# A change to a kernel

A Trainium2 kernel in raw Bass. Each change is traced through the code before it is run; then its result is given, and at the end why.

## The inputs

The reference program's inputs, by name, type and shape:

~~~text
x: float32 [16, 512, 384]
adj: float32 [16, 512, 512]
L0_gnn_Wq: float32 [384, 384]
L0_gnn_Wk: float32 [384, 384]
L0_gnn_Wv: float32 [384, 384]
L0_gnn_bv: float32 [384]
L0_gnn_Wo: float32 [384, 384]
L0_gnn_bo: float32 [384]
L1_gnn_Wq: float32 [384, 384]
L1_gnn_bq: float32 [384]
L1_gnn_Wk: float32 [384, 384]
L1_gnn_bk: float32 [384]
L1_gnn_Wv: float32 [384, 384]
L1_gnn_bv: float32 [384]
L1_gnn_beta: float32 []
~~~

## The kernel

This version passes the check below. Parts that the changes do not touch are left out, as marked.

~~~python
from contextlib import ExitStack
import concourse.bass as bass
from concourse import mybir
F32 = mybir.dt.float32
F32R = mybir.dt.float32r
ALU = mybir.AluOpType
ACT = mybir.ActivationFunctionType
P = 128
B, N, D, H = 16, 512, 384, 12
HD = D // H
GH = P // HD
G = H // GH
C = N // P
HALF = N // 2
BLOCKS = 2 * G
PAIRS = GH * BLOCKS
AHEAD = 3
STACK = 3 * HD
RING = 3
MASKED = -9000000000000000.0
LN_EPS = 1e-5
BIG = 3.0e38
# ... lines 23 to 52 stand in the diff
        self.layer, self.graph = layer, graph
    def before(self):
        if self.layer and isinstance(self.graph, int) and self.graph == 0:
            return Unit(0, B - 1)
        return Unit(self.layer, self.graph - 1)
class Signal:
    def __init__(self, sem, layer0, layer1=None):
        self.sem = sem
        self.per = (layer0, layer0 if layer1 is None else layer1)
    def at(self, unit, count):
        return unit.graph * self.per[unit.layer] + (unit.layer * B * self.per[0] + count)
    def begun(self, unit, count):
        value = self.at(unit, count)
        return not isinstance(value, int) or value > 0
# ... lines 67 to 69 left out
def two_layer_graph_attention(nc, x, adj, wq0, wk0, wv0, bv0, wo0, bo0,
                              wq1, bq1, wk1, bk1, wv1, bv1, beta, out):
    with ExitStack() as ctx:
        def sb(name, shape, dt=F32):
            return ctx.enter_context(nc.sbuf_tensor(name, [P] + shape, dt))
        def signal(name, layer0=1, layer1=None):
# ... lines 76 to 82 stand in the diff
        wo_lo = sb("wo_lo", [G, D], F32R)
        bq_col = sb("bq_col", [G])
        bk_col = sb("bk_col", [G])
        bv_row = sb("bv_row", [2, D])
# ... lines 87 to 93 stand in the diff
        att = x_in
# ... lines 95 to 107 stand in the diff
        zero_row = sb("zero_row", [2, GH])
        rinv = sb("rinv", [C, H])
        oT = sb("oT", [G, N])
        stats = sb("stats", [C, 6])
        mean_var = sb("mean_var", [C, 2])
# ... lines 113 to 115 left out
        ps_t = ctx.enter_context(nc.psum_tensor("ps_t", [P, TBANKS, C, P], F32))
        ps_o = ctx.enter_context(nc.psum_tensor("ps_o", [P, N], F32))
        ps_jobs = ctx.enter_context(nc.psum_tensor("ps_jobs", [P, 2, N], F32))
        setup_loaded = signal("setup_loaded")
        setup_pool = signal("setup_pool")
# ... lines 121 to 127 stand in the diff
        stacked = [signal(f"stacked{h}", 3 * DMA) for h in range(H)]
        scored = signal("scored", 2 * PAIRS)
        maxed = signal("maxed", 2 * PAIRS)
        expd = signal("expd", 2 * PAIRS)
        turned = signal("turned", 2 * PAIRS)
        turned_out_act = signal("turned_out_act", sum(ON_ACT))
        turned_out_dve = signal("turned_out_dve", 2 * PAIRS - sum(ON_ACT))
        o_ready, o_out = signal("o_ready", BLOCKS), signal("o_out", BLOCKS)
# ... lines 136 to 138 left out
        summed = signal("summed", C)
# ... lines 140 to 142 left out
        bias_masked = signal("bias_masked", 0, 2)
        bias_out = signal("bias_out", 2)
# ... lines 145 to 149 left out
        v_placed = signal("v_placed", G)
        bo_added = signal("bo_added", 1, 0)
        waits_carried = signal("waits_carried")
        def nodes(t, unit):
            return t[unit.graph].rearrange("(c p) d -> p c d", p=P)
# ... lines 155 to 172 stand in the diff
                body(Unit(0, graph), Unit(0, graph - 1), Unit(0, graph + 1))
            body(Unit(0, B - 1), Unit(0, B - 2), Unit(1, 0))
            body(Unit(1, 0), Unit(0, B - 1), Unit(1, 1))
            with eng.Fori(1, B - 1) as graph:
                body(Unit(1, graph), Unit(1, graph - 1), Unit(1, graph + 1))
            body(Unit(1, B - 1), Unit(1, B - 2), None)
        LAST = Unit(1, B - 1)
        weights = [(wq0, 0), (wk0, 1), (wv0, 2), (wo0, None), (wq1, 0), (wk1, 1), (wv1, 2)]
        scale = {0: float(D) ** -0.5, 4: float(HD) ** -0.5}
        block = ctx.enter_context(nc.Block())
        @block.sync
        def _(sp):
# ... lines 185 to 195 stand in the diff
                    sp.wait_ge(v_placed.sem, v_placed.at(own, G))
                if post is not None and post.layer == 0:
                    sp.wait_ge(job_ready["b"].sem, job_ready["b"].at(post, C))
                sp.dma_start(x_in[:], nodes(source, unit)).then_inc(xin_loaded.sem, DMA)
            def load_xres(unit):
                sp.dma_start(x_res[:], nodes(x1 if unit.layer else x, unit)).then_inc(xres_loaded.sem, DMA)
            def store(post):
                sp.wait_ge(normed.sem, normed.at(post, 1))
                target = out if post.layer else x1
                sp.dma_start(nodes(target, post), x_res[:]).then_inc(stored.sem, DMA)
                sp.wait_ge(stored.sem, stored.at(post, DMA))
            def stack_group(unit, g):
                sp.wait_ge(job_out["q"].sem, job_out["q"].at(unit, g + 1))
                sp.wait_ge(job_out["k"].sem, job_out["k"].at(unit, g + 1))
                for h in range(GH):
                    for row, (first, step) in enumerate(((1, 1), (0, 2), (1, 2))):
                        sp.dma_start(stack[HD * row:HD * row + HD, GH * g + h].bitcast(F32),
                                     qk[HD * h:HD * h + HD, first:first + step + 1:step, :].bitcast(F32))\
                            .then_inc(stacked[GH * g + h].sem, DMA)
# ... lines 215 to 236 stand in the diff
            sp.dma_start(bv_row[:, 0, :], bv0.partition_broadcast(P)).then_inc(setup_loaded.sem, DMA)
            sp.dma_start(bv_row[:, 1, :], bv1.partition_broadcast(P)).then_inc(setup_loaded.sem, DMA)
            sp.dma_start(bo_row[:], bo0.partition_broadcast(P)).then_inc(setup_loaded.sem, DMA)
            sp.dma_start(beta_col[:], beta.partition_broadcast(P)).then_inc(setup_loaded.sem, DMA)
            sp.dma_start(bq_col[:], bq1.rearrange("(g p) -> p g", p=P),
# ... lines 242 to 254 stand in the diff
        def _(pool):
            pool.memset(ident[:], 0.0).then_inc(setup_pool.sem, 1)
            pool.memset(pow_col[:], -0.5).then_inc(setup_pool.sem, 1)
            pool.wait_ge(setup_pool.sem, 2)
            pool.affine_select(out=ident[:], in_=ident[:], compare_op=ALU.not_equal, fill=1.0, base=0,
                               pattern=[[-1, P]], channel_multiplier=1).then_inc(setup_pool.sem, 1)
            def post_stage(post):
                if post.layer == 0:
                    pool.wait_ge(xres_loaded.sem, xres_loaded.at(post, DMA))
# ... lines 264 to 267 left out
            def place_values(unit, g):
# ... lines 269 to 272 left out
                cols = slice(P * g, P * g + P)
# ... lines 274 to 282 left out
                    place_values(nxt, 1)
            pool.wait_ge(setup_loaded.sem, 6 * DMA)
            place_values(Unit(0, 0), 0)
            place_values(Unit(0, 0), 1)
            units(pool, unit)
# ... lines 288 to 307 stand in the diff
                    if i == 0:
                        pe.wait_ge(xin_loaded.sem, xin_loaded.at(unit, DMA))
                    for c in range(C):
                        mm = pe.transpose(ps_job[:, P * c:P * c + P], x_in[:, c, P * i:P * i + P], ident[:])
                elif kind in "qk":
                    m = "qk".index(kind)
# ... lines 314 to 323 stand in the diff
                    for g in range(G):
                        mm = pe.transpose(ps_job[:, P * g:P * g + P], oT[:, g, P * i:P * i + P], ident[:])
                elif kind == "b":
                    pe.wait_ge(job_out["n"].sem, job_out["n"].at(unit, i + 1))
                    for g in range(G):
                        mm = pe.transpose(ps_job[:, P * g:P * g + P], att[:, i, P * g:P * g + P], ident[:])
                elif kind == "w":
# ... lines 331 to 348 stand in the diff
                if half == 0 and c == 0:
                    pe.wait_ge(stacked[head].sem, stacked[head].at(unit, 3 * DMA))
                if maxed.begun(unit, 2 * p + c - 1):
                    pe.wait_ge(maxed.sem, maxed.at(unit, 2 * p + c - 1))
                q0 = P * (2 * half + c)
                pe.matmul(ps_s[:, c, :], stack[0:STACK, head, 0, q0:q0 + P],
                          stack[0:STACK, head, 1, :], start=True, stop=True).then_inc(scored.sem, 1)
            def turn(unit, p, c):
                t = 2 * p + c
                out_of_bank, count = turned_out(t - TBANKS)
                if out_of_bank.begun(unit, count):
                    pe.wait_ge(out_of_bank.sem, out_of_bank.at(unit, count))
                pe.wait_ge(expd.sem, expd.at(unit, t + 1))
# ... lines 362 to 408 stand in the diff
                m = weights[i][1]
                act.wait_ge(w_loaded.sem, DMA * (i + 1))
# ... lines 411 to 419 stand in the diff
                if kind == "v":
                    if v_placed.begun(unit, 0):
                        act.wait_ge(v_placed.sem, v_placed.at(unit, 0))
# ... lines 423 to 429 stand in the diff
                    before, g = (unit, i - 1) if i else (unit.before(), G - 1)
                    for head in range(GH * g, GH * g + GH):
                        if stacked[head].begun(before, 3 * DMA):
                            act.wait_ge(stacked[head].sem, stacked[head].at(before, 3 * DMA))
                to = {"x": xT_hi[:, i, :], "q": q_hi, "k": k_hi}[kind]
                if kind in "qk" and unit.layer:
                    col = (bq_col if kind == "q" else bk_col)[:, i:i + 1]
                    done = act.activation(to, ps_job, ACT.Identity, bias=col)
                else:
                    done = act.activation(to, ps_job, ACT.Copy)
                done.then_inc(job_hi[kind].sem, 1)
            def exponentials(unit, p, c):
                b, _, _, h = place(p)
                if p % GH == 0 and c == 0:
                    if inverted.begun(unit, b - RING + 1):
                        act.wait_ge(inverted.sem, inverted.at(unit, b - RING + 1))
                act.wait_ge(maxed.sem, maxed.at(unit, 2 * p + c + 1))
                act.activation(probs[:, p % SLOTS, c, :], minus_s[:, p % SLOTS, c, :], ACT.Exp,
                               bias=minus_max[:, b % RING, c, h:h + 1], scale=-1.0,
                               accum_out=sums[:, b % RING, c, h:h + 1]).then_inc(expd.sem, 1)
            def turned_copy(unit, t):
                b, _, _, h = place(t // 2)
                c = t % 2
                if o_ready.begun(unit, b - 1):
                    act.wait_ge(o_ready.sem, o_ready.at(unit, b - 1))
                act.wait_ge(turned.sem, turned.at(unit, t + 1))
                act.activation(probsT[:, b % 2, h, :, P * c:P * c + P], ps_t[:, t % TBANKS],
                               ACT.Copy).then_inc(turned_out_act.sem, 1)
            def o_copy(unit, b):
                g, half = b // 2, b % 2
                act.wait_ge(o_ready.sem, o_ready.at(unit, b + 1))
                if g == 0:
                    if job_ready["n"].begun(unit.before(), 2 * half + 2):
                        act.wait_ge(job_ready["n"].sem, job_ready["n"].at(unit.before(), 2 * half + 2))
# ... lines 464 to 495 stand in the diff
        def _(dve):
            def carry_wait():
                dve.sem_inc(waits_carried.sem, 1)
            def split_weight(i):
                m = weights[i][1]
# ... lines 501 to 519 stand in the diff
                if p % GH == 0 and g == 0 and c == 0:
                    dve.wait_ge(bias_out.sem, bias_out.at(unit, half + 1))
                dve.wait_ge(scored.sem, scored.at(unit, 2 * p + c + 1))
                carry_wait()
                dve.tensor_tensor_reduce(minus_s[:, p % SLOTS, c, :], ps_s[:, c, :], bias[:, 2 * half + c, :],
                                         -1.0, BIG, ALU.add, ALU.min,
                                         minus_max[:, b % RING, c, h:h + 1]).then_inc(maxed.sem, 1)
            def invert(unit, b):
                g, half = b // 2, b % 2
                to = rinv[:, 2 * half:2 * half + 2, GH * g:GH * g + GH]
                dve.wait_ge(expd.sem, expd.at(unit, 2 * GH * (b + 1)))
                s, m = sums[:, b % RING], minus_max[:, b % RING]
                if unit.layer:
                    dve.reciprocal(to, s).then_inc(inverted.sem, 1)
                    return
                dve.reciprocal(to, s).then_inc(inverting.sem, 1)
                dve.tensor_scalar(zero_row[:], s, float(N), None, ALU.is_equal).then_inc(inverting.sem, 1)
                dve.wait_ge(inverting.sem, inverting.at(unit, 4 * b + 2))
                dve.scalar_tensor_tensor(zero_row[:], m, 0.0, zero_row[:], ALU.is_equal,
                                         ALU.mult).then_inc(inverting.sem, 1)
                dve.wait_ge(inverting.sem, inverting.at(unit, 4 * b + 3))
                dve.tensor_scalar(zero_row[:], zero_row[:], -1.0, 1.0, ALU.mult, ALU.add).then_inc(inverting.sem, 1)
                dve.wait_ge(inverting.sem, inverting.at(unit, 4 * b + 4))
                dve.tensor_tensor(to, to, zero_row[:], ALU.mult).then_inc(inverted.sem, 1)
            def turned_copy(unit, t):
                b, _, _, h = place(t // 2)
                c = t % 2
                if o_ready.begun(unit, b - 1):
                    dve.wait_ge(o_ready.sem, o_ready.at(unit, b - 1))
                dve.wait_ge(turned.sem, turned.at(unit, t + 1))
                dve.tensor_copy(probsT[:, b % 2, h, :, P * c:P * c + P],
                                ps_t[:, t % TBANKS]).then_inc(turned_out_dve.sem, 1)
# ... lines 552 to 568 stand in the diff
                    else:
                        done = dve.tensor_tensor(lo, ps_job, hi.bitcast(F32), ALU.subtract)
                    done.then_inc(job_out[kind].sem, 1)
                    return
                dve.wait_ge(job_ready[kind].sem, job_ready[kind].at(unit, i + 1))
                if kind == "n":
                    if i == 0 and unit.layer == 0:
# ... lines 576 to 582 stand in the diff
                                      ALU.mult).then_inc(job_out["n"].sem, 1)
                    if unit.layer:
                        if i == 0:
                            dve.wait_ge(xres_loaded.sem, xres_loaded.at(unit, DMA))
                        dve.wait_ge(job_out["n"].sem, job_out["n"].at(unit, i + 1))
                        dve.tensor_tensor(x_res[:, i, :], to, x_res[:, i, :],
                                          ALU.add).then_inc(summed.sem, 1)
# ... lines 590 to 596 left out
            def layer_norm_mean(unit):
                for c in range(C):
                    if c == 0:
                        dve.wait_ge(stats_out.sem, stats_out.at(unit, C))
                        carry_wait()
                    dve.bn_aggr(mean_var[:, c, :], stats[:, c, :]).then_inc(mean_out.sem, 1)
                dve.wait_ge(mean_out.sem, mean_out.at(unit, C))
                dve.tensor_scalar(var_eps[:], mean_var[:, :, 1], LN_EPS, None, ALU.add).then_inc(var_out.sem, 1)
            def layer_norm(unit):
                dve.wait_ge(rstd_out.sem, rstd_out.at(unit, 1))
                for c in range(C):
                    done = dve.tensor_scalar(x_res[:, c, :], x_res[:, c, :], mean_var[:, c, 0:1], rstd[:, c:c + 1],
# ... lines 609 to 654 stand in the diff
                job(*todo)
            layer_norm_mean(LAST)
            layer_norm(LAST)
_INS = ["x", "adj", "L0_gnn_Wq", "L0_gnn_Wk", "L0_gnn_Wv", "L0_gnn_bv", "L0_gnn_Wo", "L0_gnn_bo",
        "L1_gnn_Wq", "L1_gnn_bq", "L1_gnn_Wk", "L1_gnn_bk", "L1_gnn_Wv", "L1_gnn_bv", "L1_gnn_beta"]
_TRANSPOSED = ("L0_gnn_Wq", "L0_gnn_Wk", "L0_gnn_Wv", "L0_gnn_Wo")
def kernel(**inputs):
# ... lines 662 to 667 left out
    for name in _INS:
# ... lines 669 to 673 left out
        args.append(nc.dram_tensor(f"in_{name}_dram", a.shape, _mybir.dt.from_np(a.dtype), kind="ExternalInput").ap())
# ... lines 675 to 678 left out
~~~

## The check

Each version is built for the chip and then run in the instruction-level simulator with its race detector on. The run must end, and the outputs must be finite and agree with the reference within bounds. A version can fail by a data race, a semaphore race, a deadlock, NaN or inf, wrong values, a read of memory that it has not written, or a refusal by the build. The simulator fills memory that was never written with NaN and refuses most reads of bytes that still belong to an earlier tile.

## Change 1, to the kernel above

~~~diff
--- before.py
+++ after.py
@@ -23,30 +23,29 @@
 DMA = 16
 SLOTS = AHEAD + 1
 TBANKS = 3
-WHOLE = (0, 1)
-FIRST, SECOND = (0, 2), (1, 2)
-STEPS = (
-    {0: [("q", "own", 1, WHOLE)], 2: [("k", "own", 1, WHOLE)],
-     3: [("n", "post", 0, WHOLE), ("q", "own", 2, WHOLE)], 4: [("n", "post", 1, WHOLE), ("k", "own", 2, WHOLE)],
-     6: [("n", "post", 2, WHOLE), ("b", "post", 0, WHOLE)], 7: [("n", "post", 3, WHOLE), ("b", "post", 1, WHOLE)],
-     8: [("b", "post", 2, WHOLE), ("w", "post", 0, WHOLE)], 10: [("b", "post", 3, WHOLE), ("w", "post", 1, WHOLE)],
-     11: [("w", "post", 2, WHOLE)], 12: [("w", "post", 3, WHOLE), ("x", "next", 0, WHOLE)],
-     14: [("x", "next", 1, WHOLE), ("x", "next", 2, WHOLE)], 16: [("q", "next", 0, WHOLE)],
-     18: [("k", "next", 0, WHOLE)], 19: [("v", "next", 0, WHOLE)], 20: [("v", "next", 1, WHOLE)],
-     22: [("v", "next", 2, WHOLE)], 23: [("v", "next", 3, WHOLE)]},
-    {0: [("q", "own", 1, WHOLE)], 2: [("k", "own", 1, WHOLE)],
-     3: [("n", "post", 0, WHOLE), ("q", "own", 2, FIRST)], 4: [("n", "post", 1, WHOLE), ("q", "own", 2, SECOND)],
-     6: [("n", "post", 2, WHOLE), ("k", "own", 2, FIRST)], 7: [("n", "post", 3, WHOLE), ("k", "own", 2, SECOND)],
-     8: [("x", "next", 0, WHOLE)], 10: [("x", "next", 1, WHOLE)], 11: [("x", "next", 2, WHOLE)],
-     14: [("q", "next", 0, FIRST)], 15: [("q", "next", 0, SECOND)], 16: [("k", "next", 0, FIRST)],
-     18: [("k", "next", 0, SECOND)], 19: [("v", "next", 0, WHOLE)], 20: [("v", "next", 1, WHOLE)],
-     22: [("v", "next", 2, WHOLE)], 23: [("v", "next", 3, WHOLE)]},
+SLOTS_OF_UNIT = 2 * PAIRS
+PARTS = {"x": 1, "q": 2, "k": 2, "v": 2, "n": 1, "b": 1, "w": 2}
+SCHEDULES = (
+    [("n", "post", 0, 6), ("n", "post", 1, 7), ("n", "post", 2, 8), ("n", "post", 3, 9),
+     ("b", "post", 0, 10), ("b", "post", 1, 11), ("q", "own", 2, 12), ("b", "post", 2, 14),
+     ("k", "own", 2, 15), ("b", "post", 3, 17), ("w", "post", 0, 18), ("w", "post", 1, 20),
+     ("w", "post", 2, 22), ("w", "post", 3, 24), ("x", "next", 0, 26), ("x", "next", 1, 27),
+     ("x", "next", 2, 28), ("q", "next", 0, 30), ("k", "next", 0, 32), ("v", "next", 0, 34),
+     ("v", "next", 1, 36), ("v", "next", 2, 38), ("v", "next", 3, 40), ("q", "next", 1, 43),
+     ("k", "next", 1, 45)],
+    [("n", "post", 0, 6), ("n", "post", 1, 8), ("n", "post", 2, 10), ("n", "post", 3, 11),
+     ("q", "own", 2, 13), ("k", "own", 2, 15), ("x", "next", 0, 20), ("x", "next", 1, 22),
+     ("x", "next", 2, 24), ("q", "next", 0, 29), ("k", "next", 0, 31), ("v", "next", 0, 34),
+     ("v", "next", 1, 36), ("v", "next", 2, 38), ("v", "next", 3, 40), ("q", "next", 1, 43),
+     ("k", "next", 1, 45)],
 )
-FIRST_JOBS = [("x", 0), ("x", 1), ("x", 2), ("q", 0), ("k", 0), ("v", 0), ("v", 1), ("v", 2), ("v", 3)]
-def banks(jobs):
-    order = list(dict.fromkeys(jobs))
-    return {j: (len(order) - n) % 2 for n, j in enumerate(order)}
-BANK = [banks([j[:3] for step in steps.values() for j in step]) for steps in STEPS]
+FIRST_JOBS = [("x", 0), ("x", 1), ("x", 2), ("q", 0), ("k", 0), ("v", 0), ("v", 1), ("v", 2), ("v", 3),
+              ("q", 1), ("k", 1)]
+WEIGHT_SLOTS = (18, 24, 30)
+BIAS_SLOTS = (34, 44)
+NORM_SLOT = (27, 13)
+def bank(order, n):
+    return (len(order) - n) % 2
 ON_ACT = [t % 8 not in (1, 4, 6) for t in range(2 * PAIRS)]
 class Unit:
     def __init__(self, layer, graph):
@@ -76,7 +75,9 @@
             return Signal(ctx.enter_context(nc.semaphore(name)), layer0, layer1)
         x1 = nc.dram_tensor("x1_scratch", [B, N, D], F32, kind="Internal").ap()
         ident = sb("ident", [P])
-        w_raw = sb("w_raw", [G, D])
+        raw = sb("raw", [G * D])
+        w_raw = raw[:].rearrange("p (t n) -> p t n", t=G)
+        adj_raw = raw[:, 0:2 * N].rearrange("p (c n) -> p c n", c=2)
         w_hi = sb("w_hi", [3, G, D], F32R)
         w_lo = sb("w_lo", [3, G, D], F32R)
         wo_hi = sb("wo_hi", [G, D], F32R)
@@ -87,7 +88,6 @@
         bo_row = sb("bo_row", [D])
         beta_col = sb("beta_col", [1])
         pow_col = sb("pow_col", [C])
-        adj_raw = sb("adj_raw", [C, N])
         bias = sb("bias", [C, N])
         x_in = sb("x_in", [C, D])
         v_new = x_in
@@ -95,13 +95,15 @@
         x_res = sb("x_res", [C, D])
         xT_hi = sb("xT_hi", [G, N], F32R)
         xT_lo = sb("xT_lo", [G, N], F32R)
+        attT_hi = sb("attT_hi", [G, N], F32R)
+        attT_lo = sb("attT_lo", [G, N], F32R)
         qk = sb("qk", [4, N], F32R)
         q_lo, q_hi, k_hi, k_lo = (qk[:, i, :] for i in range(4))
         stack = sb("stack", [H, 2, N], F32R)
         v_sb = sb("v_sb", [G, C, P])
         minus_s = sb("minus_s", [SLOTS, 2, N])
         probs = minus_s
-        row_tmp = sb("row_tmp", [2, D])
+        row_tmp = sb("row_tmp", [D])
         probsT = sb("probsT", [2, GH, C, HALF])
         minus_max = sb("minus_max", [RING, 2, GH])
         sums = sb("sums", [RING, 2, GH])
@@ -121,7 +123,7 @@
         setup_scaled = signal("setup_scaled")
         w_loaded = signal("w_loaded")
         w_hi_out, w_lo_out = signal("w_hi_out"), signal("w_lo_out")
-        raw_loaded = [signal(f"raw_loaded{i}", DMA) for i in range(2)]
+        raw_loaded = signal("raw_loaded", 2 * DMA)
         xin_loaded = signal("xin_loaded", DMA)
         xres_loaded = signal("xres_loaded", DMA)
         stored = signal("stored", DMA)
@@ -155,18 +157,25 @@
         def turned_out(t):
             act = sum(ON_ACT[:t % (2 * PAIRS) + 1]) + t // (2 * PAIRS) * sum(ON_ACT)
             return (turned_out_act, act) if ON_ACT[t] else (turned_out_dve, t + 1 - act)
-        def jobs_at(step, own, post, nxt):
-            layer = 0 if post is None else post.layer
+        def jobs_in(slot, own, post, nxt):
+            jobs = SCHEDULES[0 if post is None else post.layer]
             found = []
-            for kind, whose, i, part in STEPS[layer].get(step, []):
+            for n, (kind, whose, i, start) in enumerate(jobs):
                 unit = {"own": own, "post": post, "next": nxt}[whose]
-                if unit is not None:
-                    found.append((kind, unit, i, part, BANK[layer][kind, whose, i]))
+                if unit is not None and start <= slot < start + PARTS[kind]:
+                    found.append((kind, unit, i, slot - start, bank(jobs, n)))
             return found
+        def jobs_done(slot, own, post, nxt):
+            return [(kind, unit, i, b) for kind, unit, i, part, b in jobs_in(slot, own, post, nxt)
+                    if part == PARTS[kind] - 1]
         def first_jobs():
-            return [(kind, Unit(0, 0), i, WHOLE, banks(FIRST_JOBS)[kind, i]) for kind, i in FIRST_JOBS]
+            return [(kind, Unit(0, 0), i, bank(FIRST_JOBS, n)) for n, (kind, i) in enumerate(FIRST_JOBS)]
         def last_jobs():
-            return [("n", LAST, i, WHOLE, i % 2) for i in range(C)]
+            return [("n", LAST, i, i % 2) for i in range(C)]
+        def coming(slot, own, nxt):
+            unit, t = (own, slot + 2 * AHEAD) if slot + 2 * AHEAD < SLOTS_OF_UNIT \
+                else (nxt, slot + 2 * AHEAD - SLOTS_OF_UNIT)
+            return None if unit is None else (unit, t // 2, t % 2)
         def units(eng, body):
             body(Unit(0, 0), None, Unit(0, 1))
             with eng.Fori(1, B - 1) as graph:
@@ -185,11 +194,11 @@
             def load_weight(i):
                 if i:
                     sp.wait_ge(w_lo_out.sem, i)
-                sp.dma_start(w_raw[:], weights[i][0].rearrange("(t p) n -> p t n", p=P)).then_inc(w_loaded.sem, DMA)
+                sp.dma_start(w_raw, weights[i][0].rearrange("(t p) n -> p t n", p=P)).then_inc(w_loaded.sem, DMA)
             def load_adj(unit, half):
-                sp.wait_ge(bias_out.sem, bias_out.at(unit, half - 1))
-                rows = slice(2 * half, 2 * half + 2)
-                sp.dma_start(adj_raw[:, rows, :], nodes(adj, unit)[:, rows, :]).then_inc(raw_loaded[half].sem, DMA)
+                if bias_out.begun(unit, half):
+                    sp.wait_ge(bias_out.sem, bias_out.at(unit, half))
+                sp.dma_start(adj_raw, nodes(adj, unit)[:, 2 * half:2 * half + 2, :]).then_inc(raw_loaded.sem, DMA)
             def load_xin(unit, own, post):
                 source = x1 if unit.layer else x
                 if own is not None:
@@ -215,22 +224,23 @@
             def unit(own, post, nxt):
                 stack_group(own, 1)
                 if nxt is not None:
-                    load_adj(nxt, 0)
-                    load_adj(nxt, 1)
-                    if post is not None and post.layer:
-                        load_xin(nxt, own, post)
+                    if nxt.layer == own.layer:
+                        load_adj(nxt, 0)
+                    else:
+                        load_weight(4)
+                    load_xin(nxt, own, post)
                 stack_group(own, 2)
-                if nxt is not None:
-                    if nxt.layer != own.layer:
-                        for i in range(4, 7):
-                            load_weight(i)
-                    if post is None or post.layer == 0:
-                        load_xin(nxt, own, post)
                 if post is not None:
                     store(post)
                     load_xres(own)
                 if nxt is not None:
+                    if nxt.layer != own.layer:
+                        load_weight(5)
+                        load_weight(6)
+                        sp.wait_ge(w_lo_out.sem, 7)
+                        load_adj(nxt, 0)
                     stack_group(nxt, 0)
+                    load_adj(nxt, 1)
             first = Unit(0, 0)
             load_xin(first, None, None)
             load_weight(0)
@@ -242,13 +252,13 @@
                          allow_slow_non_contiguous=True).then_inc(setup_loaded.sem, DMA)
             sp.dma_start(bk_col[:], bk1.rearrange("(g p) -> p g", p=P),
                          allow_slow_non_contiguous=True).then_inc(setup_loaded.sem, DMA)
-            for half in range(2):
-                rows = slice(2 * half, 2 * half + 2)
-                sp.dma_start(adj_raw[:, rows, :], nodes(adj, first)[:, rows, :]).then_inc(raw_loaded[half].sem, DMA)
             for i in range(1, 4):
                 load_weight(i)
+            sp.wait_ge(w_lo_out.sem, 4)
+            load_adj(first, 0)
             load_xres(first)
             stack_group(first, 0)
+            load_adj(first, 1)
             units(sp, unit)
             store(LAST)
         @block.gpsimd
@@ -288,20 +298,18 @@
             post_stage(LAST)
         @block.tensor
         def _(pe):
-            def products(ps, a, b, part=WHOLE):
+            def products(ps, a, b, part, of):
                 terms = [(s, m, t) for s, m in ((a[0], b[0]), (a[0], b[1]), (a[1], b[0])) for t in range(G)]
-                n, of = part
                 size = -(-len(terms) // of)
                 for k, (s, m, t) in enumerate(terms):
-                    if k // size == n:
+                    if k // size == part:
                         mm = pe.matmul(ps, s(t), m(t), start=(k == 0), stop=(k == len(terms) - 1))
                 return mm
             def cols(tile, *at):
                 lead, (a, b) = at[:-1], at[-1]
                 return lambda t: tile[(slice(None), *lead, t, slice(a, b))]
-            def job(kind, unit, i, part, bank):
-                n, of = part
-                ps_job = ps_jobs[:, bank]
+            def job(kind, unit, i, part, ps_job):
+                of = PARTS[kind]
                 w = w_hi, w_lo
                 xT = xT_hi, xT_lo
                 if kind == "x":
@@ -314,10 +322,10 @@
                     pe.wait_ge(job_out["x"].sem, job_out["x"].at(unit, G))
                     pe.wait_ge(w_lo_out.sem, 7 if unit.layer else 3)
                     mm = products(ps_job, [cols(t, m, (P * i, P * i + P)) for t in w],
-                                  [cols(t, (0, N)) for t in xT], part)
+                                  [cols(t, (0, N)) for t in xT], part, of)
                 elif kind == "v":
                     mm = products(ps_job[:, 0:D], [cols(t, (P * i, P * i + P)) for t in xT],
-                                  [cols(t, 2, (0, D)) for t in w])
+                                  [cols(t, 2, (0, D)) for t in w], part, of)
                 elif kind == "n":
                     if i == 0:
                         pe.wait_ge(o_out.sem, o_out.at(unit, BLOCKS))
@@ -331,18 +339,18 @@
                     if i == 0:
                         pe.wait_ge(w_lo_out.sem, 4)
                     pe.wait_ge(job_out["b"].sem, job_out["b"].at(unit, i + 1))
-                    mm = products(ps_job[:, 0:D], [cols(t, (P * i, P * i + P)) for t in xT],
-                                  [cols(t, (0, D)) for t in (wo_hi, wo_lo)])
-                if n == of - 1:
+                    mm = products(ps_job[:, 0:D], [cols(t, (P * i, P * i + P)) for t in (attT_hi, attT_lo)],
+                                  [cols(t, (0, D)) for t in (wo_hi, wo_lo)], part, of)
+                if part == of - 1:
                     mm.then_inc(job_ready[kind].sem, 1)
             holder = {}
             def side_job(kind, unit, i, part, bank):
-                if part[0] == 0:
+                if part == 0:
                     if bank in holder:
                         before, its_unit, n = holder[bank]
                         pe.wait_ge(job_out[before].sem, job_out[before].at(its_unit, n + 1))
                     holder[bank] = kind, unit, i
-                job(kind, unit, i, part, bank)
+                job(kind, unit, i, part, ps_jobs[:, bank])
             def score(unit, p, c):
                 _, g, half, h = place(p)
                 head = GH * g + h
@@ -362,47 +370,50 @@
                 for kc in range(C):
                     mm = pe.transpose(ps_t[:, t % TBANKS, kc, :], probs[:, p % SLOTS, c, P * kc:P * kc + P], ident[:])
                 mm.then_inc(turned.sem, 1)
-            def weigh_values(unit, b):
+            def weigh_values(unit, b, kc):
                 g, half = b // 2, b % 2
-                if half == 0:
+                if half == 0 and kc == 0:
                     pe.wait_ge(v_placed.sem, v_placed.at(unit, g + 1))
-                end = 2 * GH * (b + 1)
-                for t in {ON_ACT[t]: t for t in range(end - 8, end)}.values():
-                    in_sbuf, count = turned_out(t)
-                    pe.wait_ge(in_sbuf.sem, in_sbuf.at(unit, count))
-                if o_out.begun(unit, b):
-                    pe.wait_ge(o_out.sem, o_out.at(unit, b))
-                for kc in range(C):
-                    for h in range(GH):
-                        mm = pe.matmul(ps_o[HD * h:HD * h + HD, HALF * half:HALF * half + HALF],
-                                       v_sb[:, g, kc, HD * h:HD * h + HD], probsT[:, b % 2, h, kc, :],
-                                       start=(kc == 0), stop=(kc == C - 1))
-                mm.then_inc(o_ready.sem, 1)
+                if kc == 0:
+                    end = 2 * GH * (b + 1)
+                    for t in {ON_ACT[t]: t for t in range(end - 8, end)}.values():
+                        in_sbuf, count = turned_out(t)
+                        pe.wait_ge(in_sbuf.sem, in_sbuf.at(unit, count))
+                    if o_out.begun(unit, b):
+                        pe.wait_ge(o_out.sem, o_out.at(unit, b))
+                for h in range(GH):
+                    mm = pe.matmul(ps_o[HD * h:HD * h + HD, HALF * half:HALF * half + HALF],
+                                   v_sb[:, g, kc, HD * h:HD * h + HD], probsT[:, b % 2, h, kc, :],
+                                   start=(kc == 0), stop=(kc == C - 1))
+                if kc == C - 1:
+                    mm.then_inc(o_ready.sem, 1)
             def unit(own, post, nxt):
-                holder.update({0: ("v", own, C - 2), 1: ("v", own, C - 1)})
-                for p in range(PAIRS):
-                    coming = (own, p + AHEAD) if p + AHEAD < PAIRS else (nxt, p + AHEAD - PAIRS)
-                    for c in range(2):
-                        if coming[0] is not None:
-                            score(*coming, c)
-                        turn(own, p, c)
-                    if p % GH == 1 and p > GH:
-                        weigh_values(own, p // GH - 1)
-                    elif p == 1 and post is not None:
-                        weigh_values(post, BLOCKS - 1)
-                    for todo in jobs_at(p, own, post, nxt):
+                holder.update({0: ("q", own, 1), 1: ("k", own, 1)})
+                for slot in range(SLOTS_OF_UNIT):
+                    scoring = coming(slot, own, nxt)
+                    if scoring is not None:
+                        score(*scoring)
+                    turn(own, slot // 2, slot % 2)
+                    kc = slot % (2 * GH) - 1
+                    if 0 <= kc < C:
+                        if slot > 2 * GH:
+                            weigh_values(own, slot // (2 * GH) - 1, kc)
+                        elif post is not None:
+                            weigh_values(post, BLOCKS - 1, kc)
+                    for todo in jobs_in(slot, own, post, nxt):
                         side_job(*todo)
             pe.wait_ge(setup_pool.sem, 3)
-            for todo in first_jobs():
-                side_job(*todo)
-            for p in range(AHEAD):
-                for c in range(2):
-                    score(Unit(0, 0), p, c)
+            for kind, its_unit, i, b in first_jobs():
+                for part in range(PARTS[kind]):
+                    side_job(kind, its_unit, i, part, b)
+            for t in range(2 * AHEAD):
+                score(Unit(0, 0), t // 2, t % 2)
             units(pe, unit)
-            weigh_values(LAST, BLOCKS - 1)
+            for kc in range(C):
+                weigh_values(LAST, BLOCKS - 1, kc)
             holder.clear()
-            for todo in last_jobs():
-                side_job(*todo)
+            for kind, its_unit, i, b in last_jobs():
+                side_job(kind, its_unit, i, 0, b)
         @block.scalar
         def _(act):
             def split_weight(i):
@@ -411,9 +422,9 @@
                 if i == 4:
                     act.wait_ge(job_ready["k"].sem, job_ready["k"].at(Unit(0, B - 1), G))
                 hi = wo_hi[:] if m is None else w_hi[:, m]
-                act.activation(hi, w_raw[:], ACT.Copy, scale=scale.get(i, 1.0)).then_inc(w_hi_out.sem, 1)
-            def job(kind, unit, i, part, bank):
-                if kind not in "xqkbv" or part[0] < part[1] - 1:
+                act.activation(hi, w_raw, ACT.Copy, scale=scale.get(i, 1.0)).then_inc(w_hi_out.sem, 1)
+            def job(kind, unit, i, bank):
+                if kind not in "xqkbv":
                     return
                 ps_job = ps_jobs[:, bank]
                 act.wait_ge(job_ready[kind].sem, job_ready[kind].at(unit, i + 1))
@@ -423,7 +434,7 @@
                     act.activation(v_new[:, i, :], ps_job[:, 0:D], ACT.Copy).then_inc(job_out["v"].sem, 1)
                     return
                 if kind == "b":
-                    act.activation(xT_hi[:, :, P * i:P * i + P], ps_job[:, 0:D].rearrange("p (g q) -> p g q", g=G),
+                    act.activation(attT_hi[:, :, P * i:P * i + P], ps_job[:, 0:D].rearrange("p (g q) -> p g q", g=G),
                                    ACT.Copy).then_inc(job_hi["b"].sem, 1)
                     return
                 if kind in "qk":
@@ -464,32 +475,29 @@
                 cols = slice(HALF * half, HALF * half + HALF)
                 act.activation(oT[:, g, cols], ps_o[:, cols], ACT.Copy).then_inc(o_out.sem, 1)
             def unit(own, post, nxt):
-                for p in range(PAIRS):
-                    coming = (own, p + AHEAD) if p + AHEAD < PAIRS else (nxt, p + AHEAD - PAIRS)
-                    for c in range(2):
-                        if coming[0] is not None:
-                            exponentials(*coming, c)
-                        if c == 0:
-                            if p % GH == 2 and p > GH:
-                                o_copy(own, p // GH - 1)
-                            elif p == 2 and post is not None:
-                                o_copy(post, BLOCKS - 1)
-                            for todo in jobs_at(p - 1, own, post, nxt):
-                                job(*todo)
-                        if ON_ACT[2 * p + c]:
-                            turned_copy(own, 2 * p + c)
-                    if nxt is not None and nxt.layer != own.layer and p in (6, 8, 10):
-                        split_weight(4 + (p - 6) // 2)
-                for todo in jobs_at(PAIRS - 1, own, post, nxt):
-                    job(*todo)
+                for slot in range(SLOTS_OF_UNIT):
+                    scoring = coming(slot, own, nxt)
+                    if scoring is not None:
+                        exponentials(*scoring)
+                    if slot:
+                        for todo in jobs_done(slot - 1, own, post, nxt):
+                            job(*todo)
+                    if slot % (2 * GH) == C + 1:
+                        if slot > 2 * GH:
+                            o_copy(own, slot // (2 * GH) - 1)
+                        elif post is not None:
+                            o_copy(post, BLOCKS - 1)
+                    if ON_ACT[slot]:
+                        turned_copy(own, slot)
+                    if nxt is not None and nxt.layer != own.layer and slot in WEIGHT_SLOTS:
+                        split_weight(4 + WEIGHT_SLOTS.index(slot))
             for i in range(4):
                 split_weight(i)
             act.wait_ge(setup_scaled.sem, 1)
             for todo in first_jobs():
                 job(*todo)
-            for p in range(AHEAD):
-                for c in range(2):
-                    exponentials(Unit(0, 0), p, c)
+            for t in range(2 * AHEAD):
+                exponentials(Unit(0, 0), t // 2, t % 2)
             units(act, unit)
             o_copy(LAST, BLOCKS - 1)
         @block.vector
@@ -501,19 +509,18 @@
                 dve.wait_ge(w_hi_out.sem, i + 1)
                 hi, lo = (wo_hi[:], wo_lo[:]) if m is None else (w_hi[:, m], w_lo[:, m])
                 flat = "p t n -> p (t n)"
-                dve.scalar_tensor_tensor(lo.rearrange(flat), w_raw[:].rearrange(flat), scale.get(i, 1.0),
+                dve.scalar_tensor_tensor(lo.rearrange(flat), w_raw.rearrange(flat), scale.get(i, 1.0),
                                          hi.bitcast(F32).rearrange(flat), ALU.mult,
                                          ALU.subtract).then_inc(w_lo_out.sem, 1)
             def make_bias(unit, half):
-                rows = slice(2 * half, 2 * half + 2)
-                raw, to = adj_raw[:, rows, :], bias[:, rows, :]
-                dve.wait_ge(raw_loaded[half].sem, raw_loaded[half].at(unit, DMA))
+                to = bias[:, 2 * half:2 * half + 2, :]
+                dve.wait_ge(raw_loaded.sem, raw_loaded.at(unit, DMA * (half + 1)))
                 if unit.layer == 0:
-                    dve.tensor_scalar(to, raw, 2.0, None, ALU.mult).then_inc(bias_out.sem, 1)
+                    dve.tensor_scalar(to, adj_raw, 2.0, None, ALU.mult).then_inc(bias_out.sem, 1)
                 else:
-                    dve.tensor_scalar(to, raw, 0.0, MASKED, ALU.is_le, ALU.mult).then_inc(bias_masked.sem, 1)
+                    dve.tensor_scalar(to, adj_raw, 0.0, MASKED, ALU.is_le, ALU.mult).then_inc(bias_masked.sem, 1)
                     dve.wait_ge(bias_masked.sem, bias_masked.at(unit, half + 1))
-                    dve.scalar_tensor_tensor(to, raw, beta_col[:, 0:1], to, ALU.mult,
+                    dve.scalar_tensor_tensor(to, adj_raw, beta_col[:, 0:1], to, ALU.mult,
                                              ALU.add).then_inc(bias_out.sem, 1)
             def maxima(unit, p, c):
                 b, g, half, h = place(p)
@@ -552,17 +559,21 @@
             def row_stats(unit, c):
                 dve.wait_ge(summed.sem, summed.at(unit, c + 1))
                 dve.bn_stats(stats[:, c, :], x_res[:, c, :]).then_inc(stats_out.sem, 1)
-            def job(kind, unit, i, part, bank):
-                if part[0] < part[1] - 1 or kind == "v":
+            def job(kind, unit, i, bank):
+                if kind == "v":
                     return
                 ps_job = ps_jobs[:, bank]
                 if kind in job_hi:
                     dve.wait_ge(job_hi[kind].sem, job_hi[kind].at(unit, i + 1))
-                    hi, lo = (None, None) if kind == "b" else {"x": (xT_hi[:, i, :], xT_lo[:, i, :]), "q": (q_hi, q_lo), "k": (k_hi, k_lo)}[kind]
+                    if kind == "x":
+                        hi, lo = xT_hi[:, i, :], xT_lo[:, i, :]
+                    elif kind == "b":
+                        hi, lo = attT_hi[:, :, P * i:P * i + P], attT_lo[:, :, P * i:P * i + P]
+                    else:
+                        hi, lo = (q_hi, q_lo) if kind == "q" else (k_hi, k_lo)
                     if kind == "b":
-                        rows, wide = (slice(None), slice(None), slice(P * i, P * i + P)), "p (g q) -> p g q"
-                        done = dve.tensor_tensor(xT_lo[rows], ps_job[:, 0:D].rearrange(wide, g=G),
-                                                 xT_hi[rows].bitcast(F32), ALU.subtract)
+                        done = dve.tensor_tensor(lo, ps_job[:, 0:D].rearrange("p (g q) -> p g q", g=G),
+                                                 hi.bitcast(F32), ALU.subtract)
                     elif kind in "qk" and unit.layer:
                         col = (bq_col if kind == "q" else bk_col)[:, i:i + 1]
                         done = dve.scalar_tensor_tensor(lo, ps_job, col, hi.bitcast(F32), ALU.add, ALU.subtract)
@@ -576,7 +587,9 @@
                         dve.wait_ge(v_placed.sem, v_placed.at(unit, 2 * G))
                     if i == 0:
                         dve.wait_ge(inverted.sem, inverted.at(unit, BLOCKS))
-                    to = row_tmp[:, i % 2, :] if unit.layer else att[:, i, :]
+                    to = row_tmp[:] if unit.layer else att[:, i, :]
+                    if unit.layer and summed.begun(unit, i):
+                        dve.wait_ge(summed.sem, summed.at(unit, i))
                     dve.tensor_tensor(to.rearrange("p (h d) -> p h d", h=H),
                                       ps_job[:, 0:D].rearrange("p (h d) -> p h d", h=H),
                                       rinv[:, i, :, None].to_broadcast([P, H, HD]),
@@ -609,46 +622,40 @@
                                              ALU.subtract, ALU.mult)
                 done.then_inc(normed.sem, 1)
             def unit(own, post, nxt):
-                for p in range(PAIRS):
-                    coming = (own, p + AHEAD) if p + AHEAD < PAIRS else (nxt, p + AHEAD - PAIRS)
-                    for c in range(2):
-                        if coming[0] is not None:
-                            maxima(*coming, c)
-                        if not ON_ACT[2 * p + c]:
-                            turned_copy(own, 2 * p + c)
-                        if c == 0:
-                            for todo in jobs_at(p - 1, own, post, nxt):
-                                job(*todo)
-                    if p % GH == 2 and p > GH:
-                        invert(own, p // GH - 1)
-                    elif p == 2 and post is not None:
-                        invert(post, BLOCKS - 1)
+                for slot in range(SLOTS_OF_UNIT):
+                    scoring = coming(slot, own, nxt)
+                    if scoring is not None:
+                        maxima(*scoring)
+                    if not ON_ACT[slot]:
+                        turned_copy(own, slot)
+                    if slot:
+                        for todo in jobs_done(slot - 1, own, post, nxt):
+                            job(*todo)
+                    if slot % (2 * GH) == C:
+                        if slot > 2 * GH:
+                            invert(own, slot // (2 * GH) - 1)
+                        elif post is not None:
+                            invert(post, BLOCKS - 1)
                     if post is not None:
-                        last = 8 if post.layer else 13
-                        if p == last:
+                        if slot == NORM_SLOT[post.layer]:
                             layer_norm_mean(post)
-                        if p == last + 1:
+                        if slot == NORM_SLOT[post.layer] + 2:
                             layer_norm(post)
                     if nxt is not None:
-                        if p == 17:
-                            make_bias(nxt, 0)
-                        if p == 22:
-                            make_bias(nxt, 1)
-                        if nxt.layer != own.layer and p in (7, 9, 11):
-                            split_weight(4 + (p - 7) // 2)
-                for todo in jobs_at(PAIRS - 1, own, post, nxt):
-                    job(*todo)
+                        if slot in BIAS_SLOTS:
+                            make_bias(nxt, BIAS_SLOTS.index(slot))
+                        if nxt.layer != own.layer and slot in WEIGHT_SLOTS:
+                            split_weight(4 + WEIGHT_SLOTS.index(slot))
             dve.wait_ge(setup_loaded.sem, 6 * DMA)
             dve.tensor_scalar(bq_col[:], bq_col[:], scale[4], None, ALU.mult).then_inc(setup_scaled.sem, 1)
             for i in range(4):
                 split_weight(i)
+            for todo in first_jobs():
+                job(*todo)
             make_bias(Unit(0, 0), 0)
             make_bias(Unit(0, 0), 1)
-            for todo in first_jobs():
-                job(*todo)
-            for p in range(AHEAD):
-                for c in range(2):
-                    maxima(Unit(0, 0), p, c)
+            for t in range(2 * AHEAD):
+                maxima(Unit(0, 0), t // 2, t % 2)
             units(dve, unit)
             invert(LAST, BLOCKS - 1)
             for todo in last_jobs():
~~~

### Trace

1. The diff, hunk by hunk.
 - Constants: `STEPS` becomes `SCHEDULES` over 48 slots, with `PARTS`, `WEIGHT_SLOTS`, `BIAS_SLOTS`, `NORM_SLOT` and `bank`. This touches the two banks of `ps_jobs`.
 - SBUF: `w_raw` and `adj_raw` become views of one `raw`. `attT_hi`/`attT_lo` are added and `row_tmp` is halved.
 - `raw_loaded` becomes one semaphore counting 32 per unit.
 - `jobs_in`, `jobs_done` and `coming` replace `jobs_at`.
 - Sync queue: `load_adj`, and the order of loads in `unit` and in the prologue.
 - PE: products in parts, `w` from `attT`, `weigh_values` split by `kc`, new `holder` seeds.
 - ScalarE: slot loop, `b` into `attT_hi`, weight splits at slots 18, 24, 30.
 - VectorE: `make_bias` on the shared buffer, `row_tmp` wait, norm slots, weight splits, prologue order.

2. SBUF bytes per partition, since `attT` adds 12288 while 8192 + 1536 go. ident 512, raw 4608, w_hi+w_lo 27648, wo pair 9216, bv_row 3072, bo_row 1536, bias 8192, x_in 6144, x_res 6144, xT 12288, attT 12288, qk 8192, stack 49152, v_sb 6144, minus_s 16384, row_tmp 1536, probsT 32768, oT 6144: 211968. Small tiles (bq, bk, beta, pow, minus_max, sums, zero_row, rinv, stats, mean_var, and var_eps and rstd if four floats each) add about 620, giving 212588. The Trainium skill's SBUF page gives about 208 KiB usable, which is 212992. Little remains. Lines 113 to 115 are left out, so the total is not fully confirmed, but nothing printed exceeds the limit.

3. Job banks. `FIRST_JOBS` has 11 entries: `q1` is n=9, bank 0, and `k1` is n=10, bank 1. Layer 0 has 25 entries, with `q next 1` n=23 in bank 0 and `k next 1` n=24 in bank 1. Layer 1 has 17, with n=15 in bank 0 and n=16 in bank 1. All match `holder.update({0: ("q", own, 1), 1: ("k", own, 1)})`. Two-part jobs never overlap a job in the same bank. The last part ends at slot 46 and is drained by `jobs_done(46)` at slot 47. No job is lost.

4. Does the prologue stall? VectorE runs `first_jobs` before `make_bias`. `q1` on ScalarE waits `stacked` of group 0, which needs sync to reach `stack_group(first, 0)`. Before it stand `w_lo_out` >= 4, met by the four early splits, and `load_adj(first, 0)`, whose `bias_out.begun(first, 0)` is 0 > 0, false, so no wait. Then `load_adj(first, 1)` waits `bias_out` >= 1, met by `make_bias(.., 0)` on 16 of `raw_loaded`. The second bias waits 32. The prologue runs through.

5. A middle trip, unit (0, 5): `load_adj(nxt, 0)` waits `bias_out` >= 12, so both biases of unit 5 are finished before the buffer is overwritten. `load_adj(nxt, 1)` waits 13, met at slot 34. `make_bias(nxt, 0)` at slot 34 overwrites rows last read by block 4, whose maxima t=32..39 run at slots 26..33 on the same engine. Half 1 ends at slot 41 and is rewritten at 44. Sync's `store(post)` needs `normed` from slot 29. `stack_group(nxt, 0)` comes after it and is needed only by slot 42. This trip advances.

6. `ps_o` parts: each `kc` is a separate slot, with `start=(kc == 0)`. Half 1 starts after half 0 of the previous block has its four `kc`, so clearing the bank's bits on a quadrant cuts no open group. The `o_out` wait at `kc == 0` remains.

7. The shared `raw` at the layer change, unit (0, 15): `load_weight(4)` waits only `w_lo_out` >= 4. Can the DMA overwrite the adjacency that `make_bias(own, 1)` still reads? That bias ran at slot 44 of the previous unit. Sync has first passed `stack_group(own, 1)`, which waits `job_out["k"]` at count 2, incremented by VectorE at slot 47. VectorE is strict FIFO per the Trainium skill's PSUM page, so that later increment follows the bias instruction; the skill does not spell out completion order for this pair. Nothing here shows a failure.

8. The same unit, later splits. ScalarE and VectorE call `split_weight(4)` at slot 18, `split_weight(5)` at slot 24 and `split_weight(6)` at 30. Who delivers weight 5, and when? Sync's `unit((0,15), (0,14), (1,0))` reads in order: `stack_group(own, 1)`, `load_weight(4)`, `load_xin`, `stack_group(own, 2)`, then `store(post)`, `load_xres(own)`, and only then `load_weight(5)`.

9. `store(post)` begins `sp.wait_ge(normed.sem, normed.at(post, 1))`. For post (0, 14) the value is 14 + 1 = 15. `normed` is incremented only by `layer_norm`, `done.then_inc(normed.sem, 1)`, once per unit. Units (0,1) to (0,14) normalised posts 0 to 13, giving 14. The fifteenth comes in unit (0,15) at `slot == NORM_SLOT[post.layer] + 2`; `post.layer` is 0, so this is slot 29.

10. VectorE reaches slot 24 before slot 29. `nxt.layer != own.layer` is 1 != 0 and 24 is in `WEIGHT_SLOTS`, so it runs `split_weight(5)`: `dve.wait_ge(w_hi_out.sem, i + 1)`, value 6. ScalarE produces that sixth increment only after `act.wait_ge(w_loaded.sem, DMA * (i + 1))`, value 96. `w_loaded` then stands at 80 after weights 0 to 4. The other 16 belong to `load_weight(5)`, which sync has not issued because it waits for `normed` >= 15.

11. Does anything break the ring? `load_weight` has no other caller for i=5, no other engine adds to `w_loaded`, and `layer_norm` is not called earlier for this post. Each engine's queue takes its waits in program order. So sync waits for VectorE, VectorE for ScalarE, and ScalarE for sync. Slot 18 escapes only because `load_weight(4)` precedes the store. The old order loaded 4 to 6 before `store(post)`, with no such ring.

12. Remaining places. `row_tmp` with a single row waits `summed.at(unit, i)`, so the previous addition is finished. `attT` is written by ScalarE and VectorE before `w` reads it, through `job_out["b"]` at i + 1; the `w` jobs begin at slot 18 after all four `b` jobs. `load_xin` for layer 0 waits `job_ready["b"]` at 4, slot 17, and `x next 0` comes at 26. None of these fails.

13. Forecast. The ring in steps 8 to 11 holds on every schedule: it rests on program order and counts, not on timing. It is met in the last unit of layer 0, after fifteen units with no fault found. The tight SBUF total and the FIFO argument of step 7 are possible at most. The run is expected to stop with sync, VectorE and ScalarE waiting on each other.

Verdict before the run: it deadlocks (chance of passing: 3 in 100).

### Result

The version deadlocked.

~~~text
DeadlockException: Deadlock detected!
simulate(): machine quiescent with 12 timeline(s) still parked — deadlock:
  Core 0: DVE waits for ACT, ACT waits for SP, SP waits for DVE.
  The program has branches, so an instruction said to be still to come may never run.
  Core 0: DVE is stuck at I-8373 (TensorScalarPtr, kernel.py:512): w_hi_out (Sem104) is 5 and must be >= 6. ACT I-6304 (Activation, kernel.py:425) would add 1, but ACT is stuck at it; 1 more instruction would add to it.
  Core 0: ACT is stuck at I-6304 (Activation, kernel.py:425): w_loaded (Sem103) is 80 and must be >= 96. SP I-277 (DMACopy, kernel.py:197) would add 16, but comes 2 instructions after I-273, where SP is stuck; 1 more instruction would add to it.
  Core 0: SP is stuck at I-273 (DMACopy, kernel.py:214): normed (Sem156) is 14 and must be >= 15. DVE I-8426 (TensorScalarPtr, kernel.py:621) would add 1, but comes 39 instructions after I-8373, where DVE is stuck; 4 more instructions would add to it.
  Core 0: PE is stuck at I-2827 (Matmult, kernel.py:362): maxed (
~~~

## Trying a fix

Steps 8 to 11 found it: DVE at w_hi_out 5 of 6, ACT at w_loaded 80 of 96, SP at normed 14 of 15. Weights 5 and 6 must be issued before `store(post)`; both splits precede or do not need the store. The PE line is cut.

~~~diff
--- before.py
+++ after.py
@@ -231,4 +231,7 @@
                     load_xin(nxt, own, post)
                 stack_group(own, 2)
+                if nxt is not None and nxt.layer != own.layer:
+                    load_weight(5)
+                    load_weight(6)
                 if post is not None:
                     store(post)
@@ -236,6 +239,4 @@
                 if nxt is not None:
                     if nxt.layer != own.layer:
-                        load_weight(5)
-                        load_weight(6)
                         sp.wait_ge(w_lo_out.sem, 7)
                         load_adj(nxt, 0)
~~~

SP now needs `w_lo_out` 5 and 6, from slots 18 and 24, before it waits for `normed` 15 at slot 29. Weight 6 is loaded for slot 30, and the adjacency load still waits for 7, ahead of slot 34. Counts and SBUF bytes stay unchanged. The risk left is a fault in layer 1, whose units the stopped run never reached; its printed waits and banks show none. Chance of passing: 87 in 100.

The patched version passed the check.

The run confirms that the ring is gone and that layer 1, which the stopped run had not reached, also passes; the patched version was not run on a chip. The patch cures the fault. It keeps the slot plan, the shared `raw` and the late `load_adj(nxt, 0)`, and gives up only that, at the layer change, `store(post)` and `load_xres(own)` are issued behind weights 5 and 6. The sentence before the run that weight 6 too must be issued before `store(post)` asks too much. VectorE reaches `layer_norm` at slot 29, before `split_weight(6)` at slot 30, so by the printed order moving weight 5 alone opens this ring; that smaller patch was not run.

## Why change 1 failed

A wait ring closes when a needed increment stands behind a blocked wait in each queue; this comes from the code, whose queues take their waits in program order. In the starting kernel `load_weight(i)` for 4 to 6 stood before `store(post)`, which protected the same waits. The failing version would hang on a chip too (not run), since the ring rests only on counts and queue order; the Trainium skill's page "Debugging Trainium Hangs" lists unsatisfiable semaphore waits as a cause of hangs.

The trace in hindsight. The forecast was right. Steps 8 to 11 decided it, and the message bears them out.

Step 2 rested partly on left-out lines for `var_eps` and `rstd`; the program was built, so the tiles do fit, though the exact total stays unprinted. Step 7 left open the order between `make_bias(own, 1)` and `load_weight(4)`. The run went past that load with no race reported, and the patched version keeps `load_weight(4)` at that place and passes; the chip is not settled by this. No second fault showed.

To carry over. When work on several engines is rescheduled by slot, compare the order of a sync queue's blocking waits with the order in which each consumer reaches its own waits. If a load is queued behind the wait of a store, no engine may need that load, directly or through another engine's wait, before it has made the increment that releases the store.
